# A change to a kernel

A Trainium2 kernel in Tile for eight cores. Each change is traced through the code before it is run; then its result is given, and at the end why.

## The inputs

From the reference program:

~~~python
kernel_name = 'mk_decoder_preln_d1_seqx_r2_d578eb'
~~~

The reference program's inputs, by name, type and shape, before any split over the cores:

~~~text
x: bfloat16 [8, 512, 512]
ctx_1024: bfloat16 [8, 512, 512]
L0_attn_W_attn: bfloat16 [512, 1536]
L0_attn_b_attn: bfloat16 [1536]
L0_attn_W_proj: bfloat16 [512, 512]
L0_attn_b_proj: bfloat16 [512]
L0_attn_q_gamma: bfloat16 [32]
L0_attn_q_beta: bfloat16 [32]
L0_attn_k_gamma: bfloat16 [32]
L0_attn_k_beta: bfloat16 [32]
L0_xattn_Wq: bfloat16 [512, 512]
L0_xattn_bq: bfloat16 [512]
L0_xattn_Wk: bfloat16 [512, 512]
L0_xattn_bk: bfloat16 [512]
L0_xattn_Wv: bfloat16 [512, 512]
L0_xattn_bv: bfloat16 [512]
L0_xattn_Wo: bfloat16 [512, 512]
L0_xattn_bo: bfloat16 [512]
L0_ffn_w_gate: bfloat16 [2048, 512]
L0_ffn_w_up: bfloat16 [2048, 512]
L0_ffn_w_down: bfloat16 [512, 2048]
~~~

## The kernel

This version passes the check below.

~~~python
import contextlib
import concourse.bass as bass
import concourse.tile as tile
from concourse import mybir
DT = mybir.dt
F32, BF16, FP16 = DT.float32, DT.bfloat16, DT.float16
ALU = mybir.AluOpType
AF = mybir.ActivationFunctionType
AX = mybir.AxisListType
MESH = ("core_a", "core_b", "hbm")
P, T, D, H, HD, INNER = 128, 512, 512, 16, 32, 2048
NT = T // P
NC = D // P
UH = 4
NU = NT * H // UH
UT = H // UH
NCH = 8
EPS = 1e-5
NEG = -1e30
CAUSAL = -1e9
SCALE = HD ** -0.5
GROUPS = [list(range(8))]
def input_shard_spec():
    return {
        "x": (MESH, None, None),
        "ctx_1024": (MESH, None, None),
        "L0_ffn_w_gate": (MESH, None),
        "L0_ffn_w_up": (MESH, None),
        "L0_ffn_w_down": (None, MESH),
    }
def kernel(tc, ins, outs):
    nc = tc.nc
    out = outs[0]
    V, S, G, PE = nc.vector, nc.scalar, nc.gpsimd, nc.tensor
    with contextlib.ExitStack() as es:
        cp = es.enter_context(tc.sbuf_pool(name="const", bufs=1))
        wp = es.enter_context(tc.sbuf_pool(name="work", bufs=2))
        sp = es.enter_context(tc.sbuf_pool(name="small", bufs=4))
        ps_o = es.enter_context(tc.psum_pool(name="ps_o", bufs=1))
        wallp = es.enter_context(tc.sbuf_pool(name="wall", bufs=1))
        gup = es.enter_context(tc.sbuf_pool(name="gu", bufs=1))
        pro_stack = contextlib.ExitStack()
        pro = pro_stack.enter_context(tc.sbuf_pool(name="pro", bufs=1))
        ps_pro = pro_stack.enter_context(tc.psum_pool(name="ps_pro", bufs=7))
        mode = ["pro"]
        banks = {}
        turn, spare = [0], ["m"]
        def pm(shape, dtype=F32):
            if mode[0] == "pro":
                return ps_pro.tile(shape, dtype, name="p")
            if mode[0] == "main":
                return banks["m"].tile(shape, dtype, name="m")
            turn[0] += 1
            nm = spare[0][turn[0] % len(spare[0])]
            return banks[nm].tile(shape, dtype, name=nm)
        def pd():
            if mode[0] == "pro":
                return ps_pro.tile([P, 4, P], F32, name="p")
            if mode[0] == "tail":
                turn[0] += 1
            nm = "d" if mode[0] == "main" else "db"[turn[0] % 2]
            return banks[nm].tile([P, 4, P], F32, name=nm)
        x_sb = cp.tile([P, NT, D], BF16, name="x_sb")
        xr = ins["x"][0].rearrange("(t p) d -> p t d", p=P)
        nc.sync.dma_start(out=x_sb[:, 0], in_=xr[:, 0])
        nc.sync.dma_start(out=x_sb[:, 1], in_=xr[:, 1])
        wattn = pro.tile([P, NC, 2 * D], BF16, name="wattn")
        wattn_v = wallp.tile([P, NC, D], BF16, name="wattn_v", offset=0)
        war = ins["L0_attn_W_attn"][:, :].rearrange("(c p) o -> p c o", p=P)
        for c in range(NC):
            nc.scalar.dma_start(out=wattn[:, c], in_=war[:, c, 0:2 * D])
        nc.scalar.dma_start(out=wattn_v[:], in_=war[:, :, 2 * D:])
        nc.sync.dma_start(out=x_sb[:, 2:4], in_=xr[:, 2:4])
        rvec = {}
        for n, w in (("L0_attn_b_attn", 3 * D), ("L0_attn_q_gamma", HD), ("L0_attn_q_beta", HD), ("L0_attn_k_gamma", HD),
                     ("L0_attn_k_beta", HD), ("L0_xattn_bk", D), ("L0_xattn_bv", D), ("L0_xattn_bq", D),
                     ("L0_attn_b_proj", D), ("L0_xattn_bo", D)):
            if n in ("L0_attn_b_attn", "L0_xattn_bv"):
                rvec[n] = wallp.tile([1, w], BF16, name="row" + n, offset=16384 if n == "L0_xattn_bv" else 20480)
            else:
                rvec[n] = (cp if n in ("L0_attn_b_proj", "L0_xattn_bo") else pro).tile([1, w], BF16, name="row" + n)
        small = list(rvec)
        def load_rows(names):
            for n in names:
                nc.sync.dma_start(out=rvec[n][:], in_=ins[n][:].unsqueeze(0))
        load_rows(small[0:5])
        ctxT = wallp.tile([P, NC, T], BF16, name="ctxT", offset=4096)
        nc.sync.dma_start_transpose(out=ctxT[:], in_=ins["ctx_1024"][0])
        wT = {}
        for n in ("Wk", "Wv", "Wq", "Wo"):
            if n == "Wv":
                wT[n] = wallp.tile([P, NC, D], BF16, name="wTWv", offset=12288)
            else:
                wT[n] = (pro if n == "Wk" else cp).tile([P, NC, D], BF16, name="wT" + n)
        for n in ("Wk", "Wv"):
            nc.sync.dma_start_transpose(out=wT[n][:], in_=ins["L0_xattn_" + n][:, :])
        load_rows(small[5:])
        wproj = cp.tile([P, NC, D], BF16, name="wproj")
        nc.sync.dma_start(out=wproj[:], in_=ins["L0_attn_W_proj"][:, :].rearrange("(c p) o -> p c o", p=P))
        nc.sync.dma_start_transpose(out=wT["Wq"][:], in_=ins["L0_xattn_Wq"][:, :])
        nc.sync.dma_start_transpose(out=wT["Wo"][:], in_=ins["L0_xattn_Wo"][:, :])
        wl = gup.tile([P, 3, 1024], BF16, name="wl", offset=0)
        nc.sync.dma_start_transpose(out=wl[:, 0].rearrange("p (c o) -> p c o", c=NC), in_=ins["L0_ffn_w_gate"][:, :])
        nc.sync.dma_start_transpose(out=wl[:, 1].rearrange("p (c o) -> p c o", c=NC), in_=ins["L0_ffn_w_up"][:, :])
        nc.sync.dma_start_transpose(out=wl[:, 2].rearrange("p (c o) -> p c o", c=2), in_=ins["L0_ffn_w_down"][:, :])
        def const(shape, dtype, name, value):
            t = cp.tile(shape, dtype, name=name)
            V.memset(t[:], value)
            return t
        neghalf = const([P, 1], F32, "neghalf", -0.5)
        eps_col = const([P, 1], F32, "eps_col", EPS)
        magic = const([P, 1], F32, "magic", -1536.0)
        ident = const([P, P], BF16, "ident", 0.0)
        G.affine_select(out=ident[:], in_=ident[:], compare_op=ALU.not_equal, fill=1.0, base=0, pattern=[[-1, P]], channel_multiplier=1)
        cmask = const([P, P], BF16, "cmask", 0.0)
        G.affine_select(out=cmask[:], in_=cmask[:], compare_op=ALU.is_ge, fill=CAUSAL, base=0, pattern=[[-1, P]], channel_multiplier=1)
        hmask = const([P, 4], F32, "hmask", 1.0)
        G.affine_select(out=hmask[:], in_=hmask[:], compare_op=ALU.is_ge, fill=0.0, base=0, pattern=[[-HD, 4]], channel_multiplier=1)
        G.affine_select(out=hmask[:], in_=hmask[:], compare_op=ALU.is_ge, fill=0.0, base=HD - 1, pattern=[[HD, 4]], channel_multiplier=-1)
        ones_row = const([1, P], BF16, "ones_row", 1.0)
        ones_bf = const([P, P], BF16, "ones_bf", 1.0)
        ones_f = const([P, P], F32, "ones_f", 1.0)
        blk = const([P, P], BF16, "blk", 1.0 / HD)
        V.tensor_tensor(blk[:].rearrange("p (a b) -> p a b", a=4), blk[:].rearrange("p (a b) -> p a b", a=4),
                        hmask[:].unsqueeze(2).to_broadcast([P, 4, HD]), ALU.mult)
        cen = cp.tile([P, P], BF16, name="cen")
        V.tensor_tensor(cen[:], ident[:], blk[:], ALU.subtract)
        nident = cp.tile([P, P], BF16, name="nident")
        V.tensor_scalar(nident[:], ident[:], -1.0, None, ALU.mult)
        ident16 = cp.tile([P, P], FP16, name="ident16")
        V.tensor_copy(ident16[:], ident[:])
        tgt = cp.tile([P, UH, 8], F32, name="tgt")
        for j in range(8):
            V.memset(tgt[:, :, j:j + 1], float(2 * (31 - j) - T))
        def transpose_tile(dst, src, n):
            for a in range(0, n, 4):
                pt = pm([P, 4, P], BF16)
                for c in range(4):
                    PE.transpose(pt[:, c], src[:, (a + c) * P:(a + c + 1) * P], ident[:])
                S.copy(dst[:, a:a + 4], pt[:])
        def transpose_q(dst, src, n):
            for a in range(0, n, 4):
                pt = pm([P, 4, P], FP16)
                for c in range(4):
                    PE.transpose(pt[:, c], src[:, (a + c) * P:(a + c + 1) * P], ident16[:])
                S.activation(dst[:, a:a + 4], pt[:], AF.Identity, bias=magic[:])
        hT = wallp.tile([P, NC, T], BF16, name="hT", offset=8192)
        ln1 = {}
        def ln_stats(src, into):
            def stats():
                into["st"] = sp.tile([P, 6], F32, name="st")
                V.bn_stats(into["st"][:], src())
            def aggr():
                into["mv"] = sp.tile([P, 2], F32, name="mv")
                V.bn_aggr(into["mv"][:], into["st"][:])
            def power():
                into["rs"] = sp.tile([P, 2], F32, name="rs")
                V.tensor_scalar(into["rs"][:, 0:1], into["mv"][:, 1:2], EPS, None, ALU.add)
                G.tensor_tensor(into["rs"][:, 0:1], into["rs"][:, 0:1], neghalf[:], ALU.pow)
            return [stats, aggr, power]
        def ln_apply(eng, dst, src, ln):
            mv, rs = ln["mv"], ln["rs"]
            V.tensor_scalar(rs[:, 1:2], mv[:, 0:1], rs[:, 0:1], -1.0, ALU.mult, ALU.mult)
            eng.tensor_scalar(dst, src, rs[:, 0:1], rs[:, 1:2], ALU.mult, ALU.add)
        def ln1_stats(t):
            ln1[t] = {}
            for f in ln_stats(lambda: x_sb[:, t], ln1[t]):
                f()
        def ln1_out(t):
            h = wp.tile([P, D], BF16, name="h")
            ln_apply(V, h[:], x_sb[:, t], ln1[t])
            transpose_tile(hT[:, :, t * P:(t + 1) * P], h[:], NC)
        colf = cp.tile([P, 20], F32, name="colf")
        def columns(lo, hi):
            pc0 = pm([P, 20])
            for j in range(lo, hi):
                if j < 8:
                    row = rvec["L0_attn_b_attn"][:, j * P:(j + 1) * P]
                elif j < 12:
                    n = ("q_gamma", "q_beta", "k_gamma", "k_beta")[j - 8]
                    rep = pro.tile([1, 4, HD], BF16, name="rep" + n)
                    V.tensor_copy(rep[:], rvec["L0_attn_" + n][:].unsqueeze(1).to_broadcast([1, 4, HD]))
                    row = rep[:].rearrange("p a b -> p (a b)")
                else:
                    row = rvec["L0_xattn_bk" if j < 16 else "L0_xattn_bq"][:, (j % 4) * P:(j % 4 + 1) * P]
                PE.matmul(pc0[:, j:j + 1], row, ones_row[0:1, 0:1], start=True, stop=True)
            V.tensor_copy(colf[:, lo:hi], pc0[:, lo:hi])
            for a, b in ((8, 10), (16, 20)):
                if lo <= a < hi:
                    V.tensor_scalar(colf[:, a:b], colf[:, a:b], SCALE, None, ALU.mult)
        qT = cp.tile([P, 4, T], BF16, name="qT")
        kpad = cp.tile([P, H, T], BF16, name="kpad")
        qk = {}
        def qk_mm(b):
            pq = pm([P, T])
            for c in range(NC):
                PE.matmul(pq[:], wattn[:, c, b * P:(b + 1) * P], hT[:, c], start=c == 0, stop=c == NC - 1)
            raw = pro.tile([P, T], BF16, name="qraw", bufs=2)
            S.activation(raw[:], pq[:], AF.Identity, bias=colf[:, b:b + 1])
            qk[b] = raw
        def qk_cen(b):
            pc = pm([P, T])
            PE.matmul(pc[:], cen[:], qk[b][:], start=True, stop=True)
            sq = pro.tile([P, T], BF16, name="sq", bufs=2)
            S.activation(sq[:], pc[:], AF.Square)
            qk[b] = pc, sq
        def qk_var(b):
            pc, sq = qk[b]
            pv = pm([P, T])
            PE.matmul(pv[:], blk[:], sq[:], start=True, stop=True)
            rstd = pro.tile([P, T], F32, name="rstd", bufs=2)
            S.activation(rstd[:], pv[:], AF.Abs_reciprocal_sqrt, bias=eps_col[:])
            qk[b] = pc, rstd
        def qk_out(b):
            pc, rstd = qk.pop(b)
            j = 8 if b < 4 else 10
            qn = pro.tile([P, T], BF16, name="qn", bufs=2)
            V.scalar_tensor_tensor(qn[:], pc[:], colf[:, j:j + 1], rstd[:], ALU.mult, ALU.mult)
            if b < 4:
                V.tensor_scalar(qT[:, b], qn[:], colf[:, j + 1:j + 2], None, ALU.add)
            else:
                for r in range(4):
                    (V, G, G, V)[r].tensor_scalar(kpad[:, (b - 4) * 4 + r], qn[:], colf[:, j + 1:j + 2], hmask[:, r:r + 1], ALU.add, ALU.mult)
        vaug = cp.tile([P, NT, H, HD + 1], BF16, name="vaug")
        G.memset(vaug[:, :, :, HD:HD + 1], 1.0)
        xvaug = cp.tile([P, NT, H, HD + 1], BF16, name="xvaug")
        G.memset(xvaug[:, :, :, HD:HD + 1], 1.0)
        xkpad = cp.tile([P, H, T], BF16, name="xkpad")
        def values(dst, t, src, w, brow):
            pv = pm([P, D])
            for c in range(NC):
                PE.matmul(pv[:], src[:, c, t * P:(t + 1) * P], w[:, c], start=c == 0, stop=False)
            PE.matmul(pv[:], ones_row[:], brow, start=False, stop=True)
            S.copy(dst[:, t, :, 0:HD], pv[:].rearrange("p (h d) -> p h d", h=H))
        def v_self(t):
            values(vaug, t, hT, wattn_v, rvec["L0_attn_b_attn"][:, 2 * D:])
        def v_ctx(t):
            values(xvaug, t, ctxT, wT["Wv"], rvec["L0_xattn_bv"][:])
        def k_ctx(b):
            pk = pm([P, T])
            for c in range(NC):
                PE.matmul(pk[:], wT["Wk"][:, c, b * P:(b + 1) * P], ctxT[:, c], start=c == 0, stop=c == NC - 1)
            kt = pro.tile([P, T], BF16, name="kt")
            S.activation(kt[:], pk[:], AF.Identity, bias=colf[:, 12 + b:13 + b])
            qk["c", b] = kt
        def k_ctx_pad(b):
            kt = qk.pop(("c", b))
            for r in range(4):
                V.tensor_scalar(xkpad[:, b * 4 + r], kt[:], hmask[:, r:r + 1], None, ALU.mult)
        wscale = cp.tile([P, 9], F32, name="wscale")
        wall = None
        parts = cp.tile([P, 4], F32, name="wparts")
        allp = cp.tile([P, 8, 4], F32, name="allp")
        V.memset(parts[:], 0.0)
        def w_abs(wi):
            junk = pro.tile([P, 1024], BF16, name="junk")
            S.activation(junk[:], wl[:, wi], AF.Abs, accum_out=parts[:, wi:wi + 1])
        def w_share():
            with tc.collective(replica_groups=GROUPS, shared_outs=[allp[:]], sems=1) as cc:
                cc.remote_dma_broadcast_einops(allp[:], parts[:], remote_sem=cc.sems[0], repeat="R p f -> S p R f")
                cc.wait_inc(cc.sems[0], 16, acquire=[allp[:]])
        def w_scale():
            tot = cp.tile([P, 4], F32, name="wtot")
            V.tensor_reduce(tot[:], allp[:].rearrange("p r f -> p f r"), AX.X, ALU.add)
            pt = pm([P, 4])
            PE.matmul(pt[:, 0:3], ones_f[:], tot[:, 0:3], start=True, stop=True)
            V.tensor_scalar(wscale[:, 0:3], pt[:, 0:3], 1.0 / (D * INNER), 1e-5, ALU.mult, ALU.max)
            V.tensor_scalar(wscale[:, 3:6], wscale[:, 0:3], 0.5, None, ALU.mult)
            V.tensor_scalar(wscale[:, 6:9], wscale[:, 0:3], -0.5, None, ALU.mult)
        def w_ternary(wi):
            neg = fp.tile([P, 512], F32, name="gs")[:].bitcast(BF16)
            V.tensor_scalar(neg, wl[:, wi], wscale[:, 6 + wi:7 + wi], None, ALU.is_lt)
            V.scalar_tensor_tensor(wl[:, wi], wl[:, wi], wscale[:, 3 + wi:4 + wi], neg, ALU.is_gt, ALU.subtract)
        def w_send():
            nonlocal wall
            wall = wallp.tile([P, 8, 3, 1024], BF16, name="wall", offset=0)
            with tc.collective(replica_groups=GROUPS, shared_outs=[wall[:]], sems=1) as cc:
                cc.remote_dma_broadcast_einops(wall[:].rearrange("p r a b -> p r (a b)"), wl[:].rearrange("p a b -> p (a b)"),
                                               remote_sem=cc.sems[0], repeat="R p f -> S p R f")
                cc.wait_inc(cc.sems[0], 16, acquire=[wall[:]])
        x1s, xqs, x2s, osb, selfo = {}, {}, {}, {}, {}
        outr = out.rearrange("r (t p) d -> t p r d", p=P)
        obank = ps_o.tile([P, 3, UH, HD + 1], F32, name="obank")
        def normalize(o, o_ps):
            r = []
            def inverse():
                r.append(sp.tile([P, UH, 1], F32, name="rec"))
                V.reciprocal(r[0][:], o_ps[:, :, HD:HD + 1])
            return [inverse, lambda: V.tensor_tensor(o(), o_ps[:, :, 0:HD], r[0][:].to_broadcast([P, UH, HD]), ALU.mult)]
        def run(steps):
            for f in steps:
                f()
        ov = {}
        def out_transpose(key, o):
            ov[key] = wp.tile([P, NC, P], BF16, name="oT")
            transpose_tile(ov[key][:], o[:].rearrange("p h d -> p (h d)"), NC)
        def out_project(key, w, brow):
            pp = pm([P, D])
            for c in range(NC):
                PE.matmul(pp[:], ov[key][:, c], w[:, c], start=c == 0, stop=False)
            PE.matmul(pp[:], ones_row[:], brow[:], start=False, stop=True)
            ov[key] = pp
        sv = {}
        def self_smm(i, hs):
            nk = i + 1
            if hs[0] == 0:
                selfo[i] = wp.tile([P, H, HD], BF16, name="o"), sp.tile([P, H], F32, name="mx")
            s = pm([P, len(hs), nk * P])
            for e, h in enumerate(hs):
                PE.matmul(s[:, e], qT[:, h // 4, i * P:nk * P], kpad[:, h, 0:nk * P], start=True, stop=False)
                PE.matmul(s[:, e, i * P:nk * P], ident[:], cmask[:], start=False, stop=True)
            sv[i, hs[0]] = s
        def self_max(i, hs):
            g = len(hs)
            mx = selfo[i][1][:, hs[0]:hs[0] + g]
            V.tensor_reduce(mx, sv[i, hs[0]][:], AX.X, ALU.max)
            dg = wp.tile([P, 4, P], BF16, name="dg", bufs=4)
            if g == 1:
                G.tensor_scalar(dg[:, 0], ident[:], mx, -1.0, ALU.mult, ALU.mult)
            else:
                G.tensor_tensor(dg[:, 0:g], nident[:].unsqueeze(1).to_broadcast([P, g, P]), mx.unsqueeze(2).to_broadcast([P, g, P]), ALU.mult)
            sv[i, hs[0]] = dg
        def self_exp(i, hs):
            nk, n = i + 1, (i + 1) * len(hs)
            dg = sv[i, hs[0]]
            st = pd()
            for e, h in enumerate(hs):
                for j in range(nk):
                    o = st[:, e * nk + j]
                    PE.matmul(o, kpad[:, h, j * P:(j + 1) * P], qT[:, h // 4, i * P:nk * P], start=True, stop=False)
                    PE.matmul(o, ones_bf[:], dg[:, e], start=False, stop=j != i)
                    if j == i:
                        PE.matmul(o, cmask[:], ident[:], start=False, stop=True)
            pT = wp.tile([P, 4, P], BF16, name="pTs", bufs=3)
            S.activation(pT[:, 0:n], st[:, 0:n], AF.Exp)
            sv[i, hs[0]] = pT
        def self_pv(i, hs):
            pT = sv.pop((i, hs[0]))
            for e, h in enumerate(hs):
                for j in range(i + 1):
                    PE.matmul(obank[:, int(i == 1) if i else h // UH % 3, h % UH], pT[:, e * (i + 1) + j], vaug[:, j, h], start=j == 0, stop=j == i)
        def self_norm(i, hs):
            h = hs[-1]
            return normalize(lambda: selfo[i][0][:, h - UH + 1:h + 1], obank[:, int(i == 1) if i else h // UH % 3]) if h % UH == UH - 1 else []
        def self_ln(i):
            def add():
                x1s[i] = wp.tile([P, D], F32, name="x1", bufs=4)
                V.tensor_tensor(x1s[i][:], ov["s", i][:], x_sb[:, i], ALU.add)
            ln = sv[i] = {}
            return add, ln_stats(lambda: x1s[i][:], ln)
        def self_ln2(i):
            h2 = wp.tile([P, D], BF16, name="h")
            ln_apply(V if i == 0 else G, h2[:], x1s[i][:], sv[i])
            sv[i] = h2
        def self_ln3(i):
            h2T = wp.tile([P, NC, P], BF16, name="h2T")
            transpose_tile(h2T[:], sv[i][:], NC)
            sv[i] = h2T
        def self_q(i):
            xq = wp.tile([P, 4, P], BF16, name="xq", bufs=4)
            pq = pm([P, 4, P])
            for b in range(4):
                for c in range(NC):
                    PE.matmul(pq[:, b], wT["Wq"][:, c, b * P:(b + 1) * P], sv[i][:, c], start=c == 0, stop=c == NC - 1)
            for b in range(4):
                S.activation(xq[:, b], pq[:, b], AF.Identity, bias=colf[:, 16 + b:17 + b], scale=SCALE)
            xqs[i] = xq
        def self_steps(i):
            add, stats = self_ln(i)
            return [(0, 50, lambda: out_transpose(("s", i), selfo[i][0])), (1, 20, lambda: out_project(("s", i), wproj, rvec["L0_attn_b_proj"])),
                    (1, 47, add), (2, 0, stats), (3, 19, lambda: self_ln2(i)), (4, 20, lambda: self_ln3(i)), (5, 20, lambda: self_q(i))]
        N = NT * H
        negs, y8s, thr, cands, tops, cv = {}, {}, {}, {}, {}, {}
        cnts = cp.tile([P, NT * H], F32, name="cnts")
        def scores(nm, n):
            bank = "b" if nm == "b" else "a"
            s = banks[bank].tile([P, T], F32, name=bank)
            PE.matmul(s[:], xqs[n // H][:, n % H // 4], xkpad[:, n % H], start=True, stop=True, skip_group_check=True)
            cv[nm, n] = s
        def cand(n, chains):
            ch, rounds = [], []
            if n < N:
                cd = cv["cd", n] = fp.tile([P, NCH * 8], F32, name="cands", bufs=3)
                s = cv.pop(("a", n))
                for c in range(NCH):
                    ch.append(lambda c=c: V.max(cd[:, c * 8:(c + 1) * 8], s[:, c * (T // NCH):(c + 1) * (T // NCH)]))
            u, k = (n - 1) // UH, (n - 1) % UH
            if 0 < n <= N:
                if k == 0:
                    tops[u] = fp.tile([P, UH, 3, 8], F32, name="tops", bufs=2)
                pd = cv.pop(("cd", n - 1))
                for r in range(3):
                    rounds.append(lambda r=r: V.max(tops[u][:, k, r], pd[:]))
                    if r < 2:
                        rounds.append(lambda r=r: V.match_replace(pd[:], tops[u][:, k, r], pd[:], NEG))
                if k == UH - 1:
                    rounds += pivots(u)
            chains = [list(c) for c in chains]
            j = 0
            while j < max(len(ch), len(rounds)) or chains:
                if j < len(rounds):
                    rounds[j]()
                if j < len(ch):
                    ch[j]()
                if chains and j > 0:
                    c = chains.pop(0)
                    c.pop(0)()
                    if c:
                        chains.append(c)
                j += 1
        def pivots(u):
            hi = sp.tile([P, UH], F32, name="hi")
            def above():
                negs[u] = fp.tile([P, UH, 2], F32, name="negs", bufs=6)
                V.tensor_scalar(hi[:], tops[u][:, :, 2, 7], -1.0 - 2.0 ** -20, None, ALU.mult)
            def both():
                V.scalar_tensor_tensor(negs[u][:, :, 1], tops[u][:, :, 2, 7], -1.0 + 2.0 ** -20, hi[:], ALU.mult, ALU.max)
                G.tensor_scalar(negs[u][:, :, 0], tops[u][:, :, 0, 0], -1.0, None, ALU.mult)
            return [above, both]
        def below_sign(n):
            sg = fp.tile([P, T], BF16, name="sgn", bufs=2)
            S.activation(sg[:], cv["b", n][:], AF.Sign, bias=negs[n // UH][:, n % UH, 1:2], accum_out=cnts[:, n:n + 1])
            pen = fp.tile([P, T], BF16, name="pen", bufs=3)
            G.tensor_scalar(pen[:], sg[:], 1.0, NEG, ALU.add, ALU.mult)
            cv["pen", n] = pen
        def below_mask(n):
            PE.matmul(cv["b", n][:], ident[:], cv.pop(("pen", n))[:], start=False, stop=True, skip_group_check=True)
        def below_max(n):
            u, k = n // UH, n % UH
            if k == 0:
                y8s[u] = fp.tile([P, UH, 8], F32, name="y8", bufs=2)
            V.max(y8s[u][:, k], cv.pop(("b", n))[:])
        def thresholds(u):
            def equal():
                cv["oh", u] = wp.tile([P, UH, 8], F32, name="oh")
                V.tensor_tensor(cv["oh", u][:], cnts[:, u * UH:(u + 1) * UH].unsqueeze(2).to_broadcast([P, UH, 8]), tgt[:], ALU.is_equal)
            def add():
                thr[u] = sp.tile([P, UH], F32, name="thr")
                V.tensor_reduce(thr[u][:], cv["oh", u][:], AX.X, ALU.add)
            return [equal, lambda: V.tensor_tensor(cv["oh", u][:], cv["oh", u][:], y8s[u][:], ALU.mult), add]
        def attend_mask(n):
            u, k = n // UH, n % UH
            if mode[0] == "tail" and (k % 2 or n == N - 2):
                pen = cv["pen2", n] = fp.tile([P, T], BF16, name="pen2", bufs=3)
                V.tensor_scalar(pen[:], cv.pop(("e", n))[:], thr[u][:, k:k + 1], NEG, ALU.is_lt, ALU.mult)
                V.tensor_scalar(pen[:], pen[:], negs[u][:, k, 0:1], None, ALU.add)
                return
            lack = fp.tile([P, T], BF16, name="lack", bufs=2)
            S.activation(lack[:], cv.pop(("e", n))[:], AF.Relu, bias=thr[u][:, k:k + 1], scale=-1.0)
            pen = fp.tile([P, T], BF16, name="pen2", bufs=3)
            G.tensor_scalar(pen[:], lack[:], NEG, negs[u][:, k, 0:1], ALU.mult, ALU.add)
            cv["pen2", n] = pen
        def attend_exp(n):
            h = n % H
            pen = cv.pop(("pen2", n))
            st = pd()
            for j in range(4):
                PE.matmul(st[:, j], xkpad[:, h, j * P:(j + 1) * P], xqs[n // H][:, h // 4], start=True, stop=False)
                PE.matmul(st[:, j], pen[:, j * P:(j + 1) * P], ident[:], start=False, stop=True)
            pT = fp.tile([P, 4, P], BF16, name="pT", bufs=3)
            S.activation(pT[:], st[:], AF.Exp)
            cv["pT", n] = pT
        def attend_pv(n):
            pT = cv.pop(("pT", n))
            for j in range(4):
                PE.matmul(obank[:, 1 + n // UH % 2, n % UH], pT[:, j], xvaug[:, j, n % H], start=j == 0, stop=j == 3)
        def attend_norm(n):
            i, h = n // H, n % H
            def dst():
                if h == UH - 1:
                    osb[i] = wp.tile([P, H, HD], BF16, name="ox")
                return osb[i][:, h - UH + 1:h + 1]
            return normalize(dst, obank[:, 1 + n // UH % 2]) if h % UH == UH - 1 else []
        fst = {}
        def ffn_ln(i):
            def add():
                fst[i] = [fp.tile([P, D], F32, name="x2", bufs=2), ln]
                V.tensor_tensor(fst[i][0][:], ov["x", i][:], x1s[i][:], ALU.add)
            ln = {}
            return add, ln_stats(lambda: fst[i][0][:], ln)
        def ffn_ln2(i):
            h3 = fp.tile([P, D], F32, name="h3")
            ln_apply(V if i == NT - 1 else G, h3[:], fst[i][0][:], fst[i][1])
            fst[i][1] = h3
        def ffn_quant(i):
            def amax():
                fst[i].append(sp.tile([P, 4], F32, name="am"))
                V.tensor_reduce(fst[i][2][:, 0:1], fst[i][1][:], AX.X, ALU.max, apply_absolute_value=True)
            def inverse():
                am = fst[i][2]
                V.reciprocal(am[:, 1:2], am[:, 0:1])
            def floor():
                am = fst[i][2]
                V.tensor_scalar(am[:, 0:1], am[:, 0:1], 1e-5, 1.0 / 127, ALU.max, ALU.mult)
            def dequant():
                am = fst[i][2]
                V.tensor_scalar(am[:, 2:3], wscale[:, 0:1], am[:, 0:1], 0.5, ALU.mult, ALU.mult)
                if i < 2:
                    V.tensor_tensor(am[:, 3:4], wscale[:, 1:2], am[:, 0:1], ALU.mult)
            def quant():
                h3, am = fst[i][1:3]
                if i >= 2:
                    V.tensor_scalar(am[:, 3:4], wscale[:, 1:2], am[:, 0:1], am[:, 2:3], ALU.mult, ALU.mult)
                q16 = fp.tile([P, D], FP16, name="q16")
                (V if i == NT - 1 else G).tensor_scalar(q16[:], h3[:], am[:, 1:2], 1536.0, ALU.mult, ALU.add)
                fst[i][1:] = [am, q16]
            return [amax, floor, inverse, dequant, quant]
        def ffn_transpose(i):
            qbT = fp.tile([P, NC, P], BF16, name="qbT")
            transpose_q(qbT[:], fst[i][2][:], NC)
            fst[i][2] = qbT
            fst[i].append(gup.tile([P, INNER], F32, name="gu", offset=0))
            fst[i].append(sp.tile([P, 4], F32, name="gmax"))
        def ffn_gate(i, k):
            am, qbT = fst[i][1:3]
            pg = pm([P, 512])
            for c in range(NC):
                PE.matmul(pg[:], qbT[:, c], wall[:, 2 * k:2 * k + 2, 0, c * 256:(c + 1) * 256], start=c == 0, stop=c == NC - 1)
            th = fp.tile([P, 512], F32, name="th", bufs=2)
            S.activation(th[:], pg[:], AF.Tanh, scale=am[:, 2:3])
            if i >= 2:
                sg = fp.tile([P, 512], F32, name="sg", bufs=2)
                V.scalar_tensor_tensor(sg[:], th[:], 1.0, pg[:], ALU.add, ALU.mult)
                fst[i, k] = sg
                return
            gs = fp.tile([P, 512], F32, name="gs")
            S.activation(gs[:], pg[:], AF.Copy, scale=am[:, 2:3])
            sg = fp.tile([P, 512], F32, name="sg", bufs=2)
            G.tensor_scalar(th[:], th[:], 1.0, 1.0, ALU.mult, ALU.add)
            G.tensor_tensor(sg[:], th[:], gs[:], ALU.mult)
            fst[i, k] = sg
        def ffn_up(i, k):
            qbT = fst[i][2]
            pu = pm([P, 512])
            for c in range(NC):
                PE.matmul(pu[:], qbT[:, c], wall[:, 2 * k:2 * k + 2, 1, c * 256:(c + 1) * 256], start=c == 0, stop=c == NC - 1)
            fst[i, k] = fst[i, k], pu
        def ffn_glu(i, k):
            def mult():
                sg, pu = fst[i, k]
                am, gu = fst[i][1], fst[i][3]
                V.scalar_tensor_tensor(gu[:, k * 512:(k + 1) * 512], pu[:], am[:, 3:4], sg[:], ALU.mult, ALU.mult)
            def amax():
                V.tensor_reduce(fst[i][4][:, k:k + 1], fst[i][3][:, k * 512:(k + 1) * 512], AX.X, ALU.max, apply_absolute_value=True)
            return [mult, amax]
        def ffn_quant2(i):
            def amax():
                fst[i][1] = sp.tile([P, 3], F32, name="am2")
                V.tensor_reduce(fst[i][1][:, 0:1], fst[i][4][:], AX.X, ALU.max)
            def floor():
                am2 = fst[i][1]
                V.tensor_scalar(am2[:, 0:1], am2[:, 0:1], 1e-5, 1.0 / 127, ALU.max, ALU.mult)
            def inverse():
                V.reciprocal(fst[i][1][:, 1:2], fst[i][1][:, 0:1])
            def dequant():
                am2 = fst[i][1]
                V.tensor_tensor(am2[:, 2:3], wscale[:, 2:3], am2[:, 0:1], ALU.mult)
                fst[i][2] = fp.tile([P, INNER], FP16, name="g16")
            return [amax, floor, inverse, dequant]
        def ffn_round2(i, k):
            (V if i >= 2 else G).tensor_scalar(fst[i][2][:, k * 512:(k + 1) * 512], fst[i][3][:, k * 512:(k + 1) * 512],
                                          fst[i][1][:, 1:2], 1536.0, ALU.mult, ALU.add)
            if k == 3:
                fst[i][3] = fp.tile([P, 16, P], BF16, name="gqT")
        def ffn_transpose2(i, a):
            transpose_q(fst[i][3][:, a:a + 8], fst[i][2][:, a * P:(a + 8) * P], 8)
        def ffn_down(i, a):
            if a == 0:
                fst[i][4] = pm([P, D])
            pd, gqT = fst[i][4], fst[i][3]
            for c in range(a, a + 4):
                PE.matmul(pd[:], gqT[:, c], wall[:, c // 2, 2, (c % 2) * 512:(c % 2) * 512 + 512], start=c == 0, stop=c == 15)
        def ffn_res(i):
            x3 = wp.tile([P, D + NT], BF16, name="x3")
            V.memset(x3[:, D:], 0.0)
            if i in misses:
                V.tensor_scalar(x3[:, D:], misses[i][:], 1.0, None, ALU.min)
            V.scalar_tensor_tensor(x3[:, 0:D], fst[i][4][:], fst[i][1][:, 2:3], fst[i][0][:], ALU.mult, ALU.add)
            fst[i] = x3
        def ffn_gather(i):
            gath = fp.tile([P, 8, D + NT], BF16, name="gath")
            with tc.collective(replica_groups=GROUPS, shared_outs=[gath[:]], sems=1) as cc:
                cc.remote_dma_broadcast_einops(gath[:], fst[i][:], remote_sem=cc.sems[0], repeat="R p f -> S p R f")
                cc.wait_inc(cc.sems[0], 16, acquire=[gath[:]])
            nc.sync.dma_start(out=outr[i], in_=gath[:, :, 0:D])
            fst[i] = gath
        HF = D // 2
        def last_down(i, e):
            pd = fst[i, "down", e] = pm([P, HF])
            for c in range(16):
                o = (c % 2) * 512 + e * HF
                PE.matmul(pd[:], fst[i][3][:, c], wall[:, c // 2, 2, o:o + HF], start=c == 0, stop=c == 15)
        def last_res(i, e):
            if e == 0:
                fst[i, "x3"] = wp.tile([P, D + NT], BF16, name="x3")
            x3 = fst[i, "x3"][:, e * (HF + NT):HF + NT + e * HF]
            if e == 0:
                V.memset(x3[:, HF:], 0.0)
                if i in misses:
                    V.tensor_scalar(x3[:, HF:], misses[i][:], 1.0, None, ALU.min)
            V.scalar_tensor_tensor(x3[:, 0:HF], fst[i, "down", e][:], fst[i][1][:, 2:3], fst[i][0][:, e * HF:(e + 1) * HF], ALU.mult, ALU.add)
            fst[i, "x3", e] = x3
        def last_gather(i):
            halves = [fst[i, "x3", e] for e in range(2)]
            both = fp.tile([P, 8 * (D + NT)], BF16, name="gath")
            gath = [both[:, 0:8 * (HF + NT)].rearrange("p (r f) -> p r f", r=8), both[:, 8 * (HF + NT):].rearrange("p (r f) -> p r f", r=8)]
            with tc.collective(replica_groups=GROUPS, shared_outs=[both[:]], sems=2) as cc:
                for g, x3, sem in zip(gath, halves, cc.sems):
                    cc.remote_dma_broadcast_einops(g, x3, remote_sem=sem, repeat="R p f -> S p R f")
                for g, sem in zip(gath, cc.sems):
                    cc.wait_inc(sem, 16, acquire=[g])
            for e in range(2):
                nc.sync.dma_start(out=outr[i, :, :, e * HF:(e + 1) * HF], in_=gath[e][:, :, 0:HF])
            fst[i] = gath[0]
        misses = {}
        def count_misses():
            r = {}
            def rank():
                r["u"], r["r"] = wp.tile([P, N], F32, name="missu"), wp.tile([P, N], F32, name="missr")
                V.tensor_scalar(r["u"][:], cnts[:], 0.5, (T - 48) / 2.0, ALU.mult, ALU.add)
            def differ():
                V.tensor_tensor(r["r"][:], r["r"][:], r["u"][:], ALU.not_equal)
            def count():
                r["bad"] = sp.tile([P, NT], F32, name="bad")
                V.tensor_reduce(r["bad"][:], r["r"][:].rearrange("p (i h) -> p i h", i=NT), AX.X, ALU.add)
                misses["bad"] = r["bad"]
            return [rank, lambda: V.tensor_scalar(r["r"][:], r["u"][:], 12582912.0, None, ALU.add),
                    lambda: V.tensor_scalar(r["r"][:], r["r"][:], -12582912.0, 0.0, ALU.add, ALU.max),
                    lambda: V.tensor_scalar(r["r"][:], r["r"][:], 7.0, None, ALU.min), differ, count]
        def total_misses():
            tot = pm([P, NT])
            PE.matmul(tot[:], ones_f[:], misses["bad"][:], start=True, stop=True)
            misses[NT - 1] = sp.tile([P, NT], F32, name="miss")
            S.copy(misses[NT - 1][:], tot[:])
        def redo_if_missed():
            flag = sp.tile([P, 1 + NT], F32, name="flag")
            V.tensor_reduce(flag[:, 1:], fst[NT - 1][:, :, HF:].rearrange("p r i -> p i r"), AX.X, ALU.max)
            V.tensor_reduce(flag[:, 0:1], flag[:, 1:], AX.X, ALU.max)
            flagi = sp.tile([P, 1 + NT], DT.int32, name="flagi")
            V.tensor_copy(flagi[:], flag[:])
            misses.clear()
            missed = nc.values_load(flagi[0:1, 0:1], min_val=0, max_val=1)
            with tc.If(missed > 0):
                for i in range(NT):
                    here = nc.values_load(flagi[0:1, 1 + i:2 + i], min_val=0, max_val=1)
                    with tc.If(here > 0):
                        redo(i)
        def redo(i):
            for n in range(i * H, (i + 1) * H):
                scores("e", n)
                y = fp.tile([P, T], F32, name="gs")
                S.copy(y[:], cv.pop(("e", n))[:])
                t8 = fp.tile([P, 4, 8], F32, name="t8", bufs=2)
                for r in range(4):
                    V.max(t8[:, r], y[:])
                    V.match_replace(y[:], t8[:, r], y[:], NEG)
                V.tensor_scalar(y[:], y[:], 0.5 * NEG, NEG, ALU.is_gt, ALU.mult)
                V.tensor_scalar(t8[:, 0, 0:1], t8[:, 0, 0:1], -1.0, None, ALU.mult)
                pen = cv["pen2", n] = fp.tile([P, T], BF16, name="pen2", bufs=3)
                V.tensor_scalar(pen[:], y[:], t8[:, 0, 0:1], None, ALU.add)
                attend_exp(n)
                attend_pv(n)
                run(attend_norm(n))
            for _, _, f in ffn_steps(i):
                run(f) if isinstance(f, list) else f()
        def ffn_steps(i):
            add, stats = ffn_ln(i)
            r = [(0, 50, lambda: out_transpose(("x", i), osb[i])), (1, 20, lambda: out_project(("x", i), wT["Wo"], rvec["L0_xattn_bo"])),
                 (1, 47, add), (2, 0, stats), (3, 19, lambda: ffn_ln2(i)), (4, 0, ffn_quant(i)), (5, 50, lambda: ffn_transpose(i))]
            if i == NT - 1:
                r[2:] = [(1, 20.5, add), (1, 0, stats), (2, 13, lambda: ffn_ln2(i)), (2, 0, ffn_quant(i)), (3, 18, lambda: ffn_transpose(i))]
            for k in range(4):
                r.append((6 + 2 * k, 20, lambda k=k: ffn_gate(i, k)))
                r.append((7 + 2 * k, 20, lambda k=k: ffn_up(i, k)))
                r.append((8 + 2 * k, 0, ffn_glu(i, k)))
            r.append((15, 0, ffn_quant2(i)))
            for k in range(4):
                r.append((15 + k // 2, 46 + k % 2, lambda k=k: ffn_round2(i, k)))
            r += [(16, 50, lambda: ffn_transpose2(i, 0)), (17, 50, lambda: ffn_transpose2(i, 8))]
            if i == NT - 1:
                for e in range(2):
                    r += [(18, 20 + e, lambda e=e: last_down(i, e)), (18, 30 + e, lambda e=e: last_res(i, e))]
                return r + [(19, 60, lambda: last_gather(i))]
            r += [(18 + a // 4, 20, lambda a=a: ffn_down(i, a)) for a in range(0, 16, 4)]
            r += [(21, 46, lambda: ffn_res(i)), (22, 60, lambda: ffn_gather(i))]
            return r
        pev = [[] for _ in range(40)]
        B = (0, 4, 1, 5, 2, 6, 3, 7)
        def pat(slot, order, f):
            pev[slot].append((order, len(pev[slot]), f))
        for t, b in enumerate(B):
            pat(t, 1, lambda b=b: qk_mm(b))
            pat(t + 1, 3, lambda b=b: qk_cen(b))
            pat(t + 2, 4, lambda b=b: qk_var(b))
            pat(t + 3, 0, lambda b=b: qk_out(b))
        pat(1, 8, lambda: columns(12, 20))
        pat(6, 8, lambda: k_ctx(0))
        pat(8, 9, lambda: k_ctx_pad(0))
        pat(9, 8, lambda: v_self(0))
        for wi in range(3):
            pat(8 + wi // 2, 9, lambda wi=wi: w_abs(wi))
        pat(11, 7, lambda: v_self(1))
        pat(11, 9, w_share)
        for g, (ts, te, tp) in enumerate(((5, (10, 3), (10, 9)), (7, (10, 3.5), (10, 9)), (9, (11, 1), (11, 6)), (10, (11, 5), (12, 2)))):
            hs = tuple(range(4 * g, 4 * g + 4))
            pat(ts, 8.5, lambda hs=hs: self_smm(0, hs))
            pat(ts, 8.6, lambda hs=hs: self_max(0, hs))
            pat(*te, lambda hs=hs: self_exp(0, hs))
            pat(*tp, lambda hs=hs: self_pv(0, hs))
            pat(tp[0], tp[1] + 0.5, lambda hs=hs: run(self_norm(0, hs)))
        for j, order, f in self_steps(0):
            pat(13 + j, 2.5, (lambda f=f: run(f)) if isinstance(f, list) else f)
        for b, slot, later in ((1, 13, 13), (2, 14, 16), (3, 14, 17)):
            pat(slot, 9, lambda b=b: k_ctx(b))
            pat(later, 9.5, lambda b=b: k_ctx_pad(b))
        ms = es.enter_context(contextlib.ExitStack())
        ms.enter_context(tc.manual_schedule(engines={mybir.EngineType.PE, mybir.EngineType.Activation, mybir.EngineType.DVE, mybir.EngineType.Pool}))
        warm = pm([P, P])
        for _ in range(60):
            PE.matmul(warm[:], ones_bf[:], ones_bf[:], start=True, stop=True)
        ln1_stats(0)
        ln1_stats(1)
        ln1_out(0)
        ln1_stats(2)
        ln1_out(1)
        ln1_stats(3)
        ln1_out(2)
        ln1_out(3)
        columns(0, 12)
        for slot in pev:
            for _, _, f in sorted(slot, key=lambda e: e[:2]):
                f()
        mode[0] = "main"
        pro_stack.close()
        fp = es.enter_context(tc.sbuf_pool(name="ffn", bufs=1, reuse_waits="tile"))
        for nm, n in (("a", 2), ("b", 2), ("d", 1), ("m", 2)):
            banks[nm] = es.enter_context(tc.psum_pool(name="ps_" + nm, bufs=n, reuse_waits="tile"))
        LB, LA = 5, 11
        ev = [[] for _ in range(N + 60)]
        chains = [[] for _ in ev]
        def at(slot, order, f):
            if isinstance(f, list):
                chains[slot].append(f)
            else:
                ev[slot].append((order, len(ev[slot]), f))
        def play(slot):
            at(slot, 16, lambda: cand(slot, chains[slot]))
            for _, _, f in sorted(ev[slot], key=lambda e: e[:2]):
                f()
        scores("a", 0)
        for n in range(N):
            if n + 1 < N:
                at(n, 8.5, lambda n=n: scores("a", n + 1))
            sb = n + LB if n < N - UH else N + 1 + (n - N + UH) // 2
            late = 2 if n > N - UH else 0
            at(sb, 5.5 + late, lambda n=n: scores("b", n))
            at(sb, 6.5 + late, lambda n=n: below_sign(n))
            at(sb + 1, 7, lambda n=n: below_mask(n))
            at(sb + 1, 18, lambda n=n: below_max(n))
            if n % UH == UH - 1:
                at(sb + 2, 0, thresholds(n // UH))
            sa = n + LA
            if n >= N - 2 * UH:
                sa = N + 3 + (n - N + 2 * UH) // 2
            at(sa, 5, lambda n=n: scores("e", n))
            at(sa, 5, lambda n=n: attend_mask(n))
            if sa < N + 2:
                at(sa + 1, 6, lambda n=n: attend_exp(n))
                at(sa + 2, 17, lambda n=n: attend_pv(n))
                last = sa + 3
                if n % UH == UH - 1:
                    at(last, 0, attend_norm(n))
            else:
                last = sa + 1
                at(last, 8, lambda n=n: attend_exp(n))
                at(last, 21, lambda n=n: attend_pv(n))
                at(last, 22, lambda n=n: run(attend_norm(n)))
        for t, slot in ((2, 6), (3, 14)):
            at(slot, 35, lambda t=t: v_self(t))
        for t in range(NT):
            at(8 + t, 35, lambda t=t: v_ctx(t))
        at(0, 40, w_scale)
        for wi in range(3):
            at(wi + 1, 40, lambda wi=wi: w_ternary(wi))
        at(15, 60, w_send)
        at(last + 6, 0, count_misses())
        at(last + 9, 60, total_misses)
        start = {}
        for h in range(H):
            start[2, (h,)], start[3, (h,)] = 8 + h, 24 + h
        for h in range(0, H, 2):
            start[1, (h, h + 1)] = h // 2
        for (i, hs), t in start.items():
            at(t, 9, lambda i=i, hs=hs: self_smm(i, hs))
            at(t, 47.5, lambda i=i, hs=hs: self_max(i, hs))
            at(t + 1, 34, lambda i=i, hs=hs: self_exp(i, hs))
            at(t + 2, 17.5, lambda i=i, hs=hs: self_pv(i, hs))
            for order, f in zip((47, 48), self_norm(i, hs)):
                at(t + 2, order, f)
            if hs[-1] == H - 1:
                for j, order, f in self_steps(i):
                    at(t + 2 + j, order, f)
        between = {6: (0, 0), 7: (1, 0), 8: (2, 0), 9: (3, 0), 10: (4, 0), 11: (4, 3), 12: (5, 1), 13: (5, 2), 14: (5, 4), 15: (6, 0),
                   16: (7, 0), 17: (7, 1), 18: (8, 0), 19: (8, 1), 20: (9, 0), 21: (9, 1), 22: (9, 2)}
        for i in range(NT):
            for t, order, f in ffn_steps(i):
                slot = min(H * i + H - 1 + LA + 3, last) + t
                if i == 3 and t == 1 and isinstance(f, list):
                    order, f = 20.6, lambda f=f: run(f)
                if i == 2 and slot >= N + 3:
                    slot, second = between[t]
                    slot += N + 3
                    if order in (46, 47) and t == 16:
                        slot, order = slot - 1, order + 2
                    elif order in (20, 50):
                        order = 20 + second
                    elif isinstance(f, list) and t != 15:
                        order, f = 30 if t == 14 else 14, lambda f=f: run(f)
                at(slot, order, f)
        for slot in range(N + 3):
            play(slot)
        mode[0] = "tail"
        for slot in range(N + 3, len(ev)):
            if slot == last:
                spare[0] = "amb"
            play(slot)
        ms.close()
        redo_if_missed()
~~~

## The check

Each version is built for the chip and then run in the instruction-level simulator with its race detector on. The run must end, and the outputs must be finite and agree with the reference within bounds. A version can fail by a data race, a semaphore race, a deadlock, NaN or inf, wrong values, a read of memory that it has not written, or a refusal by the build. The simulator fills memory that was never written with NaN and refuses most reads of bytes that still belong to an earlier tile. Tile gives a tile its slot at its first write; tiles of one tag take their slots in the order in which the code first writes them, while other ready work may be reordered; a deadlock over slots is found when the kernel is built.

## Change 1, to the kernel above

~~~diff
--- before.py
+++ after.py
@@ -368,7 +368,7 @@
         def self_steps(i):
             add, stats = self_ln(i)
             return [(0, 50, lambda: out_transpose(("s", i), selfo[i][0])), (1, 20, lambda: out_project(("s", i), wproj, rvec["L0_attn_b_proj"])),
-                    (1, 47, add), (2, 0, stats), (3, 19, lambda: self_ln2(i)), (4, 20, lambda: self_ln3(i)), (5, 20, lambda: self_q(i))]
+                    (2, 0, [add] + stats), (3, 19, lambda: self_ln2(i)), (4, 20, lambda: self_ln3(i)), (5, 20, lambda: self_q(i))]
         N = NT * H
         negs, y8s, thr, cands, tops, cv = {}, {}, {}, {}, {}, {}
         cnts = cp.tile([P, NT * H], F32, name="cnts")
@@ -560,14 +560,14 @@
         def ffn_round2(i, k):
             (V if i >= 2 else G).tensor_scalar(fst[i][2][:, k * 512:(k + 1) * 512], fst[i][3][:, k * 512:(k + 1) * 512],
                                           fst[i][1][:, 1:2], 1536.0, ALU.mult, ALU.add)
-            if k == 3:
-                fst[i][3] = fp.tile([P, 16, P], BF16, name="gqT")
+            if k == 1:
+                fst[i, "T"] = fp.tile([P, 16, P], BF16, name="gqT")
         def ffn_transpose2(i, a):
-            transpose_q(fst[i][3][:, a:a + 8], fst[i][2][:, a * P:(a + 8) * P], 8)
+            transpose_q(fst[i, "T"][:, a:a + 4], fst[i][2][:, a * P:(a + 4) * P], 4)
         def ffn_down(i, a):
             if a == 0:
                 fst[i][4] = pm([P, D])
-            pd, gqT = fst[i][4], fst[i][3]
+            pd, gqT = fst[i][4], fst[i, "T"]
             for c in range(a, a + 4):
                 PE.matmul(pd[:], gqT[:, c], wall[:, c // 2, 2, (c % 2) * 512:(c % 2) * 512 + 512], start=c == 0, stop=c == 15)
         def ffn_res(i):
@@ -589,7 +589,7 @@
             pd = fst[i, "down", e] = pm([P, HF])
             for c in range(16):
                 o = (c % 2) * 512 + e * HF
-                PE.matmul(pd[:], fst[i][3][:, c], wall[:, c // 2, 2, o:o + HF], start=c == 0, stop=c == 15)
+                PE.matmul(pd[:], fst[i, "T"][:, c], wall[:, c // 2, 2, o:o + HF], start=c == 0, stop=c == 15)
         def last_res(i, e):
             if e == 0:
                 fst[i, "x3"] = wp.tile([P, D + NT], BF16, name="x3")
@@ -666,7 +666,7 @@
         def ffn_steps(i):
             add, stats = ffn_ln(i)
             r = [(0, 50, lambda: out_transpose(("x", i), osb[i])), (1, 20, lambda: out_project(("x", i), wT["Wo"], rvec["L0_xattn_bo"])),
-                 (1, 47, add), (2, 0, stats), (3, 19, lambda: ffn_ln2(i)), (4, 0, ffn_quant(i)), (5, 50, lambda: ffn_transpose(i))]
+                 (2, 0, [add] + stats), (3, 19, lambda: ffn_ln2(i)), (4, 0, ffn_quant(i)), (5, 50, lambda: ffn_transpose(i))]
             if i == NT - 1:
                 r[2:] = [(1, 20.5, add), (1, 0, stats), (2, 13, lambda: ffn_ln2(i)), (2, 0, ffn_quant(i)), (3, 18, lambda: ffn_transpose(i))]
             for k in range(4):
@@ -676,7 +676,7 @@
             r.append((15, 0, ffn_quant2(i)))
             for k in range(4):
                 r.append((15 + k // 2, 46 + k % 2, lambda k=k: ffn_round2(i, k)))
-            r += [(16, 50, lambda: ffn_transpose2(i, 0)), (17, 50, lambda: ffn_transpose2(i, 8))]
+            r += [(16 + a // 8, 20 + 30 * (a // 4 % 2), lambda a=a: ffn_transpose2(i, a)) for a in range(0, 16, 4)]
             if i == NT - 1:
                 for e in range(2):
                     r += [(18, 20 + e, lambda e=e: last_down(i, e)), (18, 30 + e, lambda e=e: last_res(i, e))]
@@ -708,7 +708,7 @@
             pat(*te, lambda hs=hs: self_exp(0, hs))
             pat(*tp, lambda hs=hs: self_pv(0, hs))
             pat(tp[0], tp[1] + 0.5, lambda hs=hs: run(self_norm(0, hs)))
-        for j, order, f in self_steps(0):
+        for j, (_, order, f) in enumerate(self_steps(0)):
             pat(13 + j, 2.5, (lambda f=f: run(f)) if isinstance(f, list) else f)
         for b, slot, later in ((1, 13, 13), (2, 14, 16), (3, 14, 17)):
             pat(slot, 9, lambda b=b: k_ctx(b))
@@ -755,8 +755,8 @@
             late = 2 if n > N - UH else 0
             at(sb, 5.5 + late, lambda n=n: scores("b", n))
             at(sb, 6.5 + late, lambda n=n: below_sign(n))
-            at(sb + 1, 7, lambda n=n: below_mask(n))
-            at(sb + 1, 18, lambda n=n: below_max(n))
+            at(sb + 1, 5.7 if sb < N else 7, lambda n=n: below_mask(n))
+            at(sb + 1, 49, lambda n=n: below_max(n))
             if n % UH == UH - 1:
                 at(sb + 2, 0, thresholds(n // UH))
             sa = n + LA
@@ -813,7 +813,7 @@
                     if order in (46, 47) and t == 16:
                         slot, order = slot - 1, order + 2
                     elif order in (20, 50):
-                        order = 20 + second
+                        order = order / 100 + 20 + second
                     elif isinstance(f, list) and t != 15:
                         order, f = 30 if t == 14 else 14, lambda f=f: run(f)
                 at(slot, order, f)
~~~

### Trace

1. The diff in order.
 - `self_steps`: the residual `add` moves from event (1, 47) to the head of the list at (2, 0). This touches the PSUM tag "m" that holds `ov["s", i]`.
 - `ffn_round2`, `ffn_transpose2`, `ffn_down`, `last_down`: `gqT` is stored under `fst[i, "T"]`, created at k == 1. Transposes go four blocks at a time.
 - `ffn_steps`: the same merge of `add`; four transposes at (16, 20), (16, 50), (17, 20), (17, 50).
 - Prologue `self_steps(0)`: enumerated by position.
 - `below_mask`: order 5.7 when `sb < N`, else 7. `below_max`: order 49 instead of 18. Both touch the two-slot PSUM tag "b".
 - `between` remap: `order / 100 + 20 + second`.

2. Merged `add` in self_steps. Does a longer hold on the `out_project` tile block PE? Take i=1: its last pair (14, 15) starts at t=7, so `out_project` is at slot 10 order 20 and the chain is in `cand(11)`, order 16. The tag "m" sequence is smm of (2, head 2) at slot 10 order 9, pp at 20, `v_ctx(2)` at 35, smm of (2, head 3) at slot 11 order 9. That last one may take pp's slot, and then PE waits for `add` on DVE. DVE before `add` holds `self_max` at slot 10 order 47.5 and the first `cand(11)` steps. Those read `scores("a", 11)`, issued at slot 10 order 8.5. None of it needs PE work after slot 11 order 9, so this costs at most a stall and no cycle.

3. Prologue positions. `enumerate` gives slots 13 to 18 for six entries at order 2.5. The list `[add] + stats` goes through `run(f)` with all steps in order, after `out_project` at slot 14. `self_ln2` follows at slot 16 and reads `sv[0]` once `mv` and `rs` exist. Closed.

4. `gqT` under its new name. Who sets `fst[i, "T"]` before its first read? For i=0 the rounds run at t=15 orders 46 and 47 (k=0, 1) and t=16 orders 46 and 47 (k=2, 3). The name is set at k=1. The transpose a=0 at t=16 order 20 reads g16 columns 0:512 (k=0). a=4 at order 50 reads 512:1024 (k=1). At t=17, a=8 reads 1024:1536 (k=2) and a=12 reads the rest (k=3). The down steps start at t=18 with all 16 blocks written. `fst[i][3]` stays `gu`, which the k=2 and k=3 rounds still read. In `redo` the list order has all four rounds before the transposes, so the name exists there too.

5. `between` remap for i=2. At t=16 the (20, 50) pair becomes 20.2 and 20.5; at t=17 `second` is 1, giving 21.2 and 21.5. Rounds k=2 and 3 move to slot-1 with order 48 and 49. The order of use is kept.

6. `below_mask` at 5.7 in the steady state. At slot sb+1 PE runs `scores("b", n+1)` at 5.5 and then the mask of n at 5.7. Its `pen` comes from Pool, after `below_sign` at slot sb order 6.5. `scores("b", n+2)` at slot sb+2 order 5.5 needs n's slot, freed by `below_max(n)` at slot sb+1 order 49, which precedes it. `thresholds` at sb+2 reads `y8s` after that. For n up to 58 this closes.

7. The end of the run, where `sb = N + 1 + (n - N + UH) // 2` and N=64, UH=4. n=59 keeps sb=64. n=60 and 61 get sb=65; n=62 and 63 get sb=66. `late` is 0 for n=60 and 2 for 61 to 63. So `scores("b", ...)` is at slot 65 order 5.5 for 60, slot 65 order 7.5 for 61, and slot 66 order 7.5 for 62 and 63.

8. Slot 65: `scores("b", 61)` at 7.5 needs the slot of n=59, freed by `below_max(59)` at slot 65 order 49. DVE before it has only `cand(65)`, n=65 > N, so just chains: `attend_norm(51)`, whose PV ran at slot 64 order 17, and `ffn_quant(2)`, which reads `h3` from slot 64. Neither needs PE after order 7.5 of slot 65. `below_mask(59)` is at order 7, ahead of the blocked scores. It resolves.

9. Slot 66: `scores("b", 62)` at order 7.5 needs a slot of tag "b". Both belong to n=60 and n=61 (`("b", 2)` gives two buffers), freed by `below_max(60)` and `below_max(61)` at slot 66 order 49. Does any DVE work in slot 66 before order 49 need PE work after order 7.5? The feed-forward of i=1 begins at slot `min(16 + 15 + 11 + 3, last)`. `last` is 71 (n=63: sa=70), so it begins at 45. Its `r += [(18 + a // 4, 20, lambda a=a: ffn_down(i, a)) ...]` puts a=12 at slot 45 + 21 = 66, order 20. Its `(21, 46, lambda: ffn_res(i))` is at slot 66, order 46. The remap concerns i == 2 only.

10. `ffn_res(1)` is `V.scalar_tensor_tensor(x3[:, 0:D], fst[i][4][:], ...)` on DVE, reading the accumulated down tile, whose last matmul (c=15) is in `ffn_down(1, 12)`. So:
 - PE at slot 66 order 7.5, `scores("b", 62)`, waits for `below_max(60)` on DVE.
 - `below_max(60)` at order 49 is behind `ffn_res(1)` at order 46 on DVE.
 - `ffn_res(1)` waits for `ffn_down(1, 12)` on PE at order 20.
 - `ffn_down(1, 12)` is behind `scores("b", 62)` on PE.
 The cycle is closed. With `below_max` at order 18 it stood ahead of `ffn_res`, and there was no edge back.

11. Can the cycle be evaded? The body runs inside `tc.manual_schedule(engines={PE, Activation, DVE, Pool})`, so the code's order is each engine's order. The Trainium skill states that VectorE is a strict FIFO and that matmuls start and complete in program order; neither lets the later matmul or the later max pass. No third "b" buffer exists: mode is still "main" at slot 66 (tail begins at N + 3 = 67), and PSUM is full with obank 1, a 2, b 2, d 1, m 2. The wait comes from the slot itself.

12. Remaining place: the `add` of ffn_steps. For i=0 to 2 it is a chain at t=2, after `out_project` at t=1. For i=3 `r[2:]` replaces the entries, with `add` still at (1, 20.5). No further fault is seen.

13. Weighing: the name change and transposes hold and the merged add at most stalls. The move of `below_max` to order 49 makes a circular wait at slot 66 that holds on every schedule keeping the code's engine order. No earlier race or unwritten read was found. The forecast is that the build finds the slot deadlock among `scores("b", 62)`, `below_max(60)`, `ffn_res(1)` and `ffn_down(1, 12)`.

Verdict before the run: it deadlocks (chance of passing: 4 in 100).

### Result

The version deadlocked.

~~~text
concourse.bass_interp.DeadlockException: Deadlock detected!
Tile b_5215 (needed by I-5216, InstMatmult from kernel.py::378) is waiting for a slot of tag 'b' (without tag= or offset=, a tile's tag is its name) of pool 'ps_b' (bufs=2); all of that tag's slots are held by b_5151, b_5169.
If the tiles on a line above must be live at the same time, raise bufs= for their tag or give some of them another tag.
Core 0, ins I-5218, InstMatmult from kernel.py::378 deadlocked waiting for instruction I-5216, InstMatmult from kernel.py::378 to start in instruction I-5218
Core 0, ins I-5220, InstActivation from kernel.py::422 deadlocked waiting for instruction I-5216, InstMatmult from kernel.py::378 to complete in instruction I-5220
Core 0, ins I-5222, InstTensorScalarPtr from kernel.py::424 deadlocked waiting for instruction I-5220, InstActivation from kernel.py::422 to complete in instruction I-5222
Core 0, ins I-5224, InstActivation from kernel.py::422 deadlocked waiting for instruction I-5218, InstMatmult from kernel.py::378 to complete in instruction I-5224
Core 0, ins I-5224, InstActivation from kernel.py::422 deadlocked waiting for instruction I-5220, InstActivation from kernel.py::422 to start in instruction I-5224
Core 0, ins I-5226, InstTensorScalarPtr from kernel.py::424 deadlocked waiting for instruction I-5224, InstActivation from kernel.py::422 to complete in instruction I-5226
Core 0, ins I-5226, InstTensorScalarPtr from kernel.py::424 deadlocked waiting for instruction I-5222, InstTensorScalarPtr from kernel.py::424 to start in instruction I-5226
Core 0, ins I-5232, InstMatmult from kernel.py::466 deadlocked waiting for instruction I-5218, InstMatmult from kernel.py::378 to start in instruction I-5232
Core 0, ins I-5233, InstMatmult from kernel.py::466 deadlocked 
~~~

## Trying a fix

Steps 9 and 10 found this fault. Tile b_5215, needed by I-5216 at line 378, fits `scores("b", 62)`; b_5151 and b_5169 fit heads 60 and 61. For `sb >= N`, `below_max` must again precede `ffn_res(1)` on DVE; order 49 can stay elsewhere.

~~~diff
--- before.py
+++ after.py
@@ -757,5 +757,5 @@
             at(sb, 6.5 + late, lambda n=n: below_sign(n))
             at(sb + 1, 5.7 if sb < N else 7, lambda n=n: below_mask(n))
-            at(sb + 1, 49, lambda n=n: below_max(n))
+            at(sb + 1, 49 if sb < N else 18, lambda n=n: below_max(n))
             if n % UH == UH - 1:
                 at(sb + 2, 0, thresholds(n // UH))
~~~

At slot 66 `below_max(60)` and `below_max(61)` now stand at order 18, ahead of `ffn_res(1)` at 46, and their masks at order 7 precede the blocked scores at 7.5. The max of n = 58 keeps order 49 in slot 64, before the scores of slot 65. No tile or buffer is added. The remaining risk is a fault after slot 66 that the deadlock hid, in the remapped tail of i = 2 or its rotating PSUM banks; the order of their calls looks unchanged. Chance of passing: 88 in 100.

The patched version passed the check.

The run confirms that moving the late maxima back removes the deadlock, and that nothing behind it fails; the patched version was not run on a chip. It cures the fault. For n = 59 to 63 it gives up the later `below_max`; n = 59, 62 and 63 were not tested separately. The sentence above on `sb >= N` gives a reason that fits only n = 60 and 61. The max of n = 59 is in slot 65, ahead of `ffn_res(1)` at either order, and by step 8 it could have stayed at 49. The maxima of n = 62 and 63 are in slot 67, behind `ffn_res(1)` at either order. By the code, `below_max(62)` must be early for another reason. In slot 67 the mode is "tail", and the first `pd()` there, in `attend_exp(55)` at order 8, takes tag `b` and the slot of n = 62. With `below_max(62)` at order 49 that release would stand behind `attend_norm(55)` at order 22 on DVE, which needs `attend_pv(55)`, queued on PE behind `attend_exp(55)`. Order 18 removes this second cycle too; no printed run shows it alone. No other place needs mending. "heads 60 and 61" are values of n: with `H` = 16 they are heads 12 and 13 of i = 3.

## Why change 1 failed

The rule is a slot wait inside fixed engine orders: `manual_schedule` keeps the code's order on PE and DVE, so a refill must not wait for a release that stands behind DVE work which itself needs PE work queued after the refill. It comes from the code and the message. In the passing kernel order 18 put the max before `ffn_res(1)` at order 46.

On a chip. The build stops while the instructions are being ordered, so no program exists and nothing reaches a chip.

The trace in hindsight. The forecast was right, and steps 9 and 10 decided it. Recounted: `sb`, `late`, `last` = 71, the feed-forward start at 45, the eight PSUM banks and the transpose columns all agree. Step 2's list of DVE work ahead of the `add` leaves out `below_max(4)`, which the change itself put at slot 10 order 49. It needs nothing on PE later than `below_mask(4)` at slot 10 order 5.7, so the conclusion of step 2 stands. In step 11 the remark on `mode` has no bearing, since `scores` takes `banks[bank]` in every mode; the two buffers of the tag are enough. The mode does matter one slot later: steps 12 and 13 miss the second cycle, in slot 67, where `pd()` in tail mode draws on tag `b`, so "No further fault is seen" in step 12 is too favourable.

The result confirms the wait on tag `b` with two holders, but prints neither the DVE link nor the n values. Step 2 traced the longer hold of the `out_project` tile only for i = 1, and step 12 only placed the feed-forward adds by slot. The patched version keeps both merged adds and the `gqT` change, so in the simulator these do no damage.

To carry over. When the release of a tile is moved later in a fixed engine order, find every call that refills its tag, including helpers that change tags with a mode. List what now stands ahead of the release on its engine, especially where two refills share a slot of the schedule at the end of the loop. Check whether any of it needs, directly or through other engines, work queued behind the refill on the refill's engine.
